# Layer one: interleaving the x·W1 blocks with the edge-table transposes, and reordering the loads and take-start work around them

A Trainium2 kernel in raw Bass, reviewed for correctness before it was run.

## The reference

~~~python
import numpy as np
import jax
import jax.numpy as jnp
def _softmax(x, axis=-1):
    return jax.nn.softmax(x, axis=axis)
def _gelu(x):
    return jax.nn.gelu(x, approximate=True)
def _silu(x):
    return jax.nn.silu(x)
def _sigmoid(x):
    return jax.nn.sigmoid(x)
def _layernorm(x, axis=-1, eps=1e-05):
    m = jnp.mean(x, axis=axis, keepdims=True)
    v = jnp.var(x, axis=axis, keepdims=True)
    return (x - m) / jnp.sqrt(v + eps)
def _scatter_add(tgt, idx, src, axis=0):
    return tgt.at[idx].add(src)
def _segment_sum(src, seg, n):
    return jax.ops.segment_sum(src, seg, n)
kernel_name = 'mk_gnn_ffn_d1_gnn_r8_21ac81'
def setup_inputs(seed: int=0):
    np.random.seed(seed)
    _w = jnp.asarray
    def _rec_inputs():
        import jax
        import jax.numpy as jnp
        _gk = jax.random.key(seed)
        x = -0.0003713 + 1 * jax.random.normal(jax.random.fold_in(_gk, 1), (6250, 256), jnp.float32)
        _s = jax.random.randint(jax.random.fold_in(_gk, 2), (100000,), 0, 6250, jnp.int32)
        _d = jax.random.randint(jax.random.fold_in(_gk, 3), (100000,), 0, 6250, jnp.int32)
        _loop = jnp.arange(6250, dtype=jnp.int32)
        src = jnp.concatenate([_s, _d, _loop])
        dst = jnp.concatenate([_d, _s, _loop])
        _o = jnp.argsort(dst, stable=True)
        src = src[_o]
        dst = dst[_o]
        return (x, src, dst)
    x, src, dst = _rec_inputs()
    def _L0_gnn_setup():
        import jax, jax.numpy as jnp
        import numpy as np
        N_NODES = 6250
        def _gcn_conv(x, W, b, src, dst, n):
            h = x @ W
            loop = jnp.arange(n, dtype=src.dtype)
            src_sl = jnp.concatenate([src, loop])
            dst_sl = jnp.concatenate([dst, loop])
            deg = jax.ops.segment_sum(jnp.ones_like(dst_sl, dtype=h.dtype), dst_sl, num_segments=n)
            dinv = jnp.where(deg > 0, jax.lax.rsqrt(deg), 0.0)
            norm = dinv[src_sl] * dinv[dst_sl]
            msgs = h[src_sl] * norm[:, None]
            out = jax.ops.segment_sum(msgs, dst_sl, num_segments=n)
            return out + b
        key = jax.random.key(seed)
        k0, k1, k2, k3 = jax.random.split(key, 4)
        d = 256
        E = 50000
        scale = 1.0 / np.sqrt(d)
        x = jax.random.normal(k0, (N_NODES, d), dtype=jnp.float32)
        edge_index = jax.random.randint(k1, (2, E), 0, N_NODES, dtype=jnp.int64)
        W1 = jax.random.normal(k2, (d, d), dtype=jnp.float32) * scale
        b1 = jnp.zeros((d,), dtype=jnp.float32)
        W2 = jax.random.normal(k3, (d, d), dtype=jnp.float32) * scale
        b2 = jnp.zeros((d,), dtype=jnp.float32)
        return {'x': x, 'edge_index': edge_index, 'W1': W1, 'b1': b1, 'W2': W2, 'b2': b2}
    _L0_gnn_all = _L0_gnn_setup()
    _L0_gnn_in = {k: v for k, v in _L0_gnn_all.items() if k in ('W1', 'b1', 'W2', 'b2')}
    del _L0_gnn_all
    def _L0_ffn_setup():
        import jax, jax.numpy as jnp
        import numpy as np
        TOP_K = 2
        LN_EPS = 1e-05
        key = jax.random.key(seed)
        ks = jax.random.split(key, 8)
        B, S, D, E, H = (16, 1024, 256, 8, 1024)
        x = jax.random.normal(ks[0], (B, S, D), dtype=jnp.float32)
        Wr = jax.random.normal(ks[1], (D, E), dtype=jnp.float32) * 0.1
        br = jnp.zeros((E,), dtype=jnp.float32)
        ln_g = jnp.ones((E, D), dtype=jnp.float32)
        ln_b = jnp.zeros((E, D), dtype=jnp.float32)
        W1 = jax.random.normal(ks[2], (E, D, H), dtype=jnp.float32) * (1.0 / np.sqrt(D))
        b1 = jnp.zeros((E, H), dtype=jnp.float32)
        W2 = jax.random.normal(ks[3], (E, H, D), dtype=jnp.float32) * (1.0 / np.sqrt(H))
        b2 = jnp.zeros((E, D), dtype=jnp.float32)
        return {'x': x, 'Wr': Wr, 'br': br, 'ln_g': ln_g, 'ln_b': ln_b, 'W1': W1, 'b1': b1, 'W2': W2, 'b2': b2}
    _L0_ffn_all = _L0_ffn_setup()
    _L0_ffn_in = {k: v for k, v in _L0_ffn_all.items() if k in ('Wr', 'br', 'ln_g', 'ln_b', 'W1', 'b1', 'W2', 'b2')}
    del _L0_ffn_all
    return {'x': x, 'src': src, 'dst': dst, 'L0_gnn_W1': _L0_gnn_in['W1'], 'L0_gnn_b1': _L0_gnn_in['b1'], 'L0_gnn_W2': _L0_gnn_in['W2'], 'L0_gnn_b2': _L0_gnn_in['b2'], 'L0_ffn_Wr': _L0_ffn_in['Wr'], 'L0_ffn_br': _L0_ffn_in['br'], 'L0_ffn_ln_g': _L0_ffn_in['ln_g'], 'L0_ffn_ln_b': _L0_ffn_in['ln_b'], 'L0_ffn_W1': _L0_ffn_in['W1'], 'L0_ffn_b1': _L0_ffn_in['b1'], 'L0_ffn_W2': _L0_ffn_in['W2'], 'L0_ffn_b2': _L0_ffn_in['b2']}
def reference(x, src, dst, L0_gnn_W1, L0_gnn_b1, L0_gnn_W2, L0_gnn_b2, L0_ffn_Wr, L0_ffn_br, L0_ffn_ln_g, L0_ffn_ln_b, L0_ffn_W1, L0_ffn_b1, L0_ffn_W2, L0_ffn_b2):
    import jax
    import jax.numpy as jnp
    def _L0_gnn_ref(x, edge_index, W1, b1, W2, b2):
        import jax, jax.numpy as jnp
        import numpy as np
        N_NODES = 6250
        def _gcn_conv(x, W, b, src, dst, n):
            h = x @ W
            loop = jnp.arange(n, dtype=src.dtype)
            src_sl = jnp.concatenate([src, loop])
            dst_sl = jnp.concatenate([dst, loop])
            deg = jax.ops.segment_sum(jnp.ones_like(dst_sl, dtype=h.dtype), dst_sl, num_segments=n)
            dinv = jnp.where(deg > 0, jax.lax.rsqrt(deg), 0.0)
            norm = dinv[src_sl] * dinv[dst_sl]
            msgs = h[src_sl] * norm[:, None]
            out = jax.ops.segment_sum(msgs, dst_sl, num_segments=n)
            return out + b
        src, dst = (edge_index[0], edge_index[1])
        h = _gcn_conv(x, W1, b1, src, dst, N_NODES)
        h = jax.nn.relu(h)
        h = _gcn_conv(h, W2, b2, src, dst, N_NODES)
        h = jax.nn.relu(h)
        return h
    def _L0_ffn_ref(x, Wr, br, ln_g, ln_b, W1, b1, W2, b2):
        import jax, jax.numpy as jnp
        import numpy as np
        TOP_K = 2
        LN_EPS = 1e-05
        B, S, D = x.shape
        N = B * S
        xt = x.reshape(N, D)
        logits = xt @ Wr + br
        probs = jax.nn.softmax(logits, axis=-1)
        top_p, top_idx = jax.lax.top_k(probs, TOP_K)
        weights = top_p / top_p.sum(axis=-1, keepdims=True)
        mu = xt.mean(axis=-1, keepdims=True)
        var = ((xt - mu) ** 2).mean(axis=-1, keepdims=True)
        xn = (xt - mu) * jax.lax.rsqrt(var + LN_EPS)
        xe = xn[None, :, :] * ln_g[:, None, :] + ln_b[:, None, :]
        h = jax.nn.gelu(jnp.einsum('end,edh->enh', xe, W1) + b1[:, None, :], approximate=False)
        y = jnp.einsum('enh,ehd->end', h, W2) + b2[:, None, :]
        y_tok = jnp.transpose(y, (1, 0, 2))
        sel = jnp.take_along_axis(y_tok, top_idx[:, :, None], axis=1)
        out = (weights[:, :, None] * sel).sum(axis=1)
        return out.reshape(B, S, D)
    edge_index = jnp.stack([src, dst])
    x = x + _L0_gnn_ref(_layernorm(x, axis=-1), edge_index, L0_gnn_W1, L0_gnn_b1, L0_gnn_W2, L0_gnn_b2)
    x = x + _L0_ffn_ref(_layernorm(x, axis=-1)[None], L0_ffn_Wr, L0_ffn_br, L0_ffn_ln_g, L0_ffn_ln_b, L0_ffn_W1, L0_ffn_b1, L0_ffn_W2, L0_ffn_b2)[0]
    return x
_drawn_inputs = setup_inputs
def setup_inputs(seed=0):
    import zlib
    import numpy as np
    out = dict(_drawn_inputs(seed))
    spreads = {'L0_gnn_b1': (0.0, 0.1),
     'L0_gnn_b2': (0.0, 0.1),
     'L0_ffn_br': (0.0, 0.1),
     'L0_ffn_ln_g': (1.0, 0.2),
     'L0_ffn_ln_b': (0.0, 0.1),
     'L0_ffn_b1': (0.0, 0.1),
     'L0_ffn_b2': (0.0, 0.1)}
    factors = {}
    for name, (base, spread) in spreads.items():
        noise = np.random.default_rng([zlib.crc32(name.encode()), seed]).standard_normal(out[name].shape)
        drawn = base * np.exp(spread * noise) if base else spread * noise
        out[name] = jnp.asarray(drawn.astype(out[name].dtype))
    for name, factor in factors.items():
        out[name] = (out[name] * factor).astype(out[name].dtype)
    return out
~~~

## The kernel before

This version passed the check below.

Parts that the change does not touch are left out, as marked.

~~~python
from contextlib import ExitStack
import concourse.bass as bass
from concourse import mybir
P = 128
D = 256
KF = D // P
NODES = 6250
BLOCKS = -(-NODES // P)
PAD_NODES = BLOCKS * P
ROWS = PAD_NODES + P
EDGES = 206250
EDGE_TILES = -(-EDGES // P)
WIN = 8
WINS = PAD_NODES // WIN
EDGE_PAD = EDGE_TILES * P + 36 * P
BLOCK_WINS = P // WIN
CELLS = WIN * BLOCKS
ITEMS = EDGES // P + WINS
ITEM_COLS = -(-ITEMS // P)
EXPERTS = 8
HIDDEN = 1024
HB = HIDDEN // P
PAIR = 2 * P
PAIRS = (2 * PAD_NODES + EXPERTS * (PAIR - 1)) // PAIR
TOKEN_TILES = 2 * PAIRS
SLOTS = TOKEN_TILES * P
EPS = 1e-5
SCALE = 64.0
# ... lines 29 to 33 left out
ALU = mybir.AluOpType
ACT = mybir.ActivationFunctionType
AX = mybir.AxisListType
GRP = 13
GROUPS = EDGE_TILES // GRP
DIFFS = 6
HRING = 4
HTURNS = GROUPS // HRING
BANK = 512
RING = 4
U = 7
TURNS = BLOCKS // U
R = BLOCKS
LANES = 7
G = 3
ADJ_TURNS = BLOCKS
ADJ_ITEMS = ADJ_TURNS * R
BANKS = 4
COUNT_SCALE = 0.25
STEP = 2
BANK_ITEMS = 5
SPAN = BANK_ITEMS * STEP
BANKS_ALL = NODES // SPAN
COLS = -(-BANKS_ALL // P)
COL_ITEMS = BANK_ITEMS * P
ALL_ITEMS = COLS * COL_ITEMS
CELLS2 = STEP * BLOCKS
CHUNK = 4 * P
FOLDS = ((0, 2), (2, 4), (4, 5))
LANE_BANKS = 3
RING_BANKS = 4 * LANE_BANKS
SLOTS_R = RING_BANKS * BANK_ITEMS
SEEK_V = 3
FINE_V = 2
X_LOADS = 7
PAD_DST = 1 << 14
DENSE = 40
TAKEN = BLOCKS - DENSE
TAKE_MOST = 35
TAKE_LAST = 31
TAKES = [(g, j) for g in range(TAKEN) for j in range(TAKE_MOST if g < TAKEN - 1 else TAKE_LAST)]
TAKE_RING, TAKE_GROUP = 8, 5
ADJ_HALF, ADJ_RING = (BLOCKS + 1) // 2, 3
TAKE_GROUPS = -(-len(TAKES) // TAKE_GROUP)
TAKE_FROM, TAKE_END = 40, 505
TAKE_AT = [TAKE_FROM + i * (TAKE_END - TAKE_FROM) // len(TAKES) for i in range(len(TAKES))]
BANKS_D = DENSE * P // SPAN
COLS_D = BANKS_D // P
LAST = [(P * (b + 1) - 1) // SPAN for b in range(DENSE)]
FIRST_AT, FIRST_PARTS = 14, 6
assert FIRST_AT > LAST[0] + 1 and FIRST_AT + FIRST_PARTS < LAST[1] + BANKS
LAG_SUM, SUM_PARTS = 2, 10
LAG_COMBINE, LAG_HIGH, LAG_LOW = 12, 15, 28
X_EACH, X_RING = BLOCKS // X_LOADS, 2
XW_FIRST, XW_EACH = 14, 5
XW_LAST = XW_FIRST + (COLS - 1) * XW_EACH
LATE = BLOCKS - XW_LAST
LOW_LATER = 2
COL_BLOCKS = P * SPAN // P
PARTS = 5
ROW = D + EXPERTS
W_COLS = KF * HIDDEN
HELD = 4
W_EVERY = 3
TOP_ENDS = (8, 16, 24, 32, 40, 44, 49)
TOP_MOST = max(e - a for a, e in zip((0,) + TOP_ENDS, TOP_ENDS))
TOP_VALUE = 2048
VALUES = -(-PAD_NODES // TOP_VALUE)
LIST_RING = 4
M = 4
PAIR_TURNS = PAIRS // M
POOL_HOLDS = 3 * M + 3
assert NODES % SPAN == 0 and BLOCKS % X_LOADS == 0 and P % STEP == 0 and COLS + 2 <= X_LOADS
assert KF * HIDDEN == HB * D and TOP_ENDS[-1] == BLOCKS and VALUES * TOKEN_TILES <= BANK
assert W_EVERY * (2 * EXPERTS - 1) + 1 < BLOCKS
assert GROUPS * GRP == EDGE_TILES and HTURNS * HRING == GROUPS and TURNS * U == BLOCKS
assert R % LANES == 0 and G < BANKS and ITEMS <= ADJ_ITEMS and ADJ_ITEMS <= ITEM_COLS * P and PAIR_TURNS * M == PAIRS
PLAN_PARTS, PLAN = [], 0
# ... lines 112 to 115 left out
class Kernel:
# ... lines 117 to 119 left out
    def sb(self, name, shape, dt):
        return self.ctx.enter_context(self.nc.sbuf_tensor(name, shape, dt))
    def dr(self, name, shape, dt):
        return self.nc.dram_tensor(name, shape, dt, kind="Internal").ap()
def local(nc, st):
    def banks(name, shape, dt):
        n = -(-shape[1] // BANK) * BANK
        return st.enter_context(nc.psum_tensor(name, [P, n], dt))[0:shape[0], 0:shape[1]]
    sems = []
    def sem(name):
        sems.append(nc.alloc_semaphore(name))
# ... lines 131 to 135 left out
    return lambda name, shape, dt: st.enter_context(nc.sbuf_tensor(name, shape, dt)), banks, sem
def hold_waits(k, eng, place=0):
    if eng is k.nc.gpsimd:
        last = k.held_pool[:, POOL_HOLDS:]
        eng.tensor_tensor(k.held_pool[:, place:place + 1], last, last, ALU.add)
    else:
        eng.memset(k.held_dve[:], 0.0)
def since(u):
    return RING if u >= RING else U - max(v for v in range(U) if v % RING == u)
def bc(ap, shape):
    return ap.to_broadcast(shape)
def build_constants(k):
# ... lines 148 to 180 left out
    k.rows1_out = k.nc.alloc_semaphore("rows1_out")
    k.adj_in = [k.nc.alloc_semaphore(f"adj_in{q}") for q in range(ADJ_RING)]
# ... lines 183 to 191 left out
ROW_ORDER = [r for n in range(BLOCKS) for r in rows_at(n)]
ROW_PLACE = {r: i for i, r in enumerate(ROW_ORDER)}
DONE = ([a + LAG_SUM + SUM_PARTS - 1 for a in LAST]
        + [max(n for n, (g, j) in zip(TAKE_AT, TAKES) if g == t) for t in range(TAKEN)])
DONE[0] = FIRST_AT + FIRST_PARTS - 1
ENDED = sorted(range(BLOCKS), key=lambda b: (DONE[b], b < DENSE))
PLACE = {b: i for i, b in enumerate(ENDED)}
# ... lines 199 to 202 left out
class Order:
    def __init__(self, taken):
        self.dense = DENSE if taken else BLOCKS
        self.slots = PARTS * self.dense
        done = {b: PARTS * b + PARTS - 1 for b in range(self.dense)}
        self.takes = {}
        begin = PARTS
        for g in range(BLOCKS - self.dense):
            end = PARTS * (1 + (g + 1) * (self.dense - 3) // TAKEN) + 1
            items = [i for i, (t, j) in enumerate(TAKES) if t == g]
            for i in items:
                self.takes[i] = begin + (i - items[0]) * (end + 1 - begin) // len(items)
            begin, done[self.dense + g] = end + 1, self.takes[items[-1]]
        self.blocks = sorted(done, key=lambda b: done[b])
        self.place = {b: i for i, b in enumerate(self.blocks)}
# ... lines 218 to 227 left out
def in_pairs(eng, total, turn):
# ... lines 229 to 231 left out
    with eng.Fori(0, (total - peeled) // 2) as n:
        if peeled == 3:
            turn(2 * n + 3, 1, n + 2, False)
            turn(2 * n + 4, 0, n + 3, False)
        else:
            turn(2 * n + 2, 0, n + 2, False)
            turn(2 * n + 3, 1, n + 2, False)
# ... lines 239 to 249 left out
def build_layer_one(k, gst):
    nc = k.nc
    own = lambda name, shape, dt: gst.enter_context(nc.sbuf_tensor(name, shape, dt))
# ... lines 253 to 255 left out
    with ExitStack() as st:
# ... lines 257 to 337 left out
        ps = st.enter_context(nc.psum_tensor("mp", [P, BANKS * BANK], fp32))
# ... lines 339 to 356 left out
        chunk_in = [sem(f"m_chunk{c}") for c in range(COLS)]
        got = [sem(f"m_got{c}") for c in range(COLS)]
        stored = [sem(f"m_stored{q}") for q in range(2)]
        block = st.enter_context(nc.Block())
# ... lines 361 to 375 left out
        def halves(ap):
            return ap.rearrange("p (c n) -> p c n", c=KF)
        def xw_between(c):
            return range(XW_FIRST + (c - 1) * XW_EACH, XW_FIRST + c * XW_EACH)
        def at_lag(n, lag):
            return [b for b in ENDED if DONE[b] + lag == n]
        def copies(c):
            return 2 * len(FOLDS) * (c + 1) if c < COLS_D else 2 * len(FOLDS) * COLS_D + len(FOLDS)
        def ps_sum(b):
            return ps_o[b % 2] if b < DENSE else ps_x[(b - DENSE) % 2]
        STEPS = max(DONE) + LAG_LOW + 1
        @block.sync
        def _(sp):
# ... lines 389 to 393 left out
                sp.dma_start(xs[:, g * X_EACH:(g + 1) * X_EACH, :].rearrange("p b d -> p (b d)").rearrange("p (c n) -> p c n", c=KF),
                             k.io["x_turned"][:, o:o + n].rearrange("(c p) n -> p c n", p=P)).then_inc(xt_in[g], 16)
            def load_x(g):
                n = X_EACH
                if g >= X_RING:
                    sp.wait_ge(norm_ready, (g - X_RING + 1) * X_EACH)
                sp.dma_start(x_bufs[g % X_RING][:, 0:n, :],
                             k.io["x"][g * n * P:(g + 1) * n * P, :].rearrange("(b p) d -> p b d", p=P)).then_inc(x_in[g], 16)
            load_turned(0)
            load_x(0)
            load_turned(1)
            load_x(1)
            sp.wait_ge(first_ready, 1)
            load_turned(2)
            load_x(2)
            sp.wait_ge(got[0], 16 * BANK_ITEMS)
            load_turned(3)
            load_x(3)
            sp.wait_ge(got[1], 16 * BANK_ITEMS)
            load_x(4)
            sp.wait_ge(got[2], 16 * BANK_ITEMS)
            load_turned(4)
            load_x(5)
            load_x(6)
            sp.wait_ge(got[3], 16 * BANK_ITEMS)
            load_turned(5)
            load_turned(6)
            sp.dma_start(brow[:], k.io["L0_gnn_b1"][None, :].to_broadcast([P, D])).then_inc(b_in, 16)
            for g in range(X_LOADS):
                sp.wait_ge(xt_in[g], 16)
            sp.wait_ge(b_in, 16)
            def together():
                n = BLOCKS // X_LOADS
                for g in range(X_LOADS):
                    sp.wait_ge(lo_done, max(ROW_PLACE[r] for r in range(g * n, (g + 1) * n)) + 1)
                    sp.dma_start(k.rows_d[0][g * n * P:(g + 1) * n * P, :].rearrange("(b p) d -> p b d", p=P),
                                 k.rows[0][:, g * n:(g + 1) * n, :]).then_inc(rows0_out, 16)
                for n in range(STEPS):
                    for b in range(DENSE):
                        if LAST[b] + 1 == n:
                            sp.wait_ge(looped, b + 1)
                            sp.dma_start(k.adj[b], counts[:, b % 2].rearrange("p h d -> p (h d)")).then_inc(stored[b % 2], 16)
                    if n == BANKS_D:
                        sp.wait_ge(bank_done, BANKS_D)
                        sp.wait_ge(stored[0], 16)
                        sp.wait_ge(stored[1], 16)
                        for m in range(ADJ_RING):
                            load_adj(k, sp, m)
# ... lines 442 to 450 left out
        def _(pool):
# ... lines 452 to 464 left out
            for c in range(COLS):
                pool.wait_ge(tiles_ready, 1 if c < SEEK_V else 2)
                pool.indirect_dma_start(
                    out=chunk[:, c, :], out_offset=None, in_=k.io["dst"].rearrange("(t e) -> t e", e=P),
                    in_offset=bass.IndirectOffsetOnAxis(ap=tile_i[:, c:c + 1], axis=0)).then_inc(chunk_in[c], 16)
            for c in range(COLS):
                pool.wait_ge(first_ready, c + 1)
                for j in range(BANK_ITEMS):
                    start = bass.IndirectOffsetOnAxis(ap=first_i[:, c, j:j + 1], axis=0)
                    pool.indirect_dma_start(out=edges[:, c, j, :], out_offset=None, in_=k.io["edges"], in_offset=start).then_inc(got[c], 16)
            pool.wait_ge(starts_ready, 2)
            for g in range(TAKEN):
# ... lines 477 to 489 left out
            def together():
                takes = iter(range(len(TAKES)))
                i = next(takes)
                for n in range(STEPS):
# ... lines 494 to 496 left out
                    if n == TAKE_FROM - 12:
                        pool.wait_ge(norm_ready, BLOCKS)
                        pool.wait_ge(rows0_out, 16 * X_LOADS)
                        pool.wait_ge(take_ready, 2)
                    while i is not None and n >= (TAKE_FROM - 12 if i < TAKE_RING else TAKE_AT[i - TAKE_RING]):
                        take(i)
                        i = next(takes, None)
# ... lines 504 to 506 left out
        def _(dve):
            count = [0]
            def link(ins):
                count[0] += 1
                ins.then_inc(step, 1)
                dve.wait_ge(step, count[0])
            def loads(*gs):
                for g in gs:
                    dve.wait_ge(x_in[g], 16)
# ... lines 516 to 568 left out
            def table(c):
                dve.wait_ge(got[c], 16 * BANK_ITEMS)
                shape = [P, BANK_ITEMS, P]
                nc.vector.tensor_tensor(code[:, c], rows_d[:, c, :, 0:P], bc(aim[:, c, :, None], shape), ALU.subtract)
# ... lines 573 to 577 left out
                nc.vector.scalar_tensor_tensor(code[:, c], code[:, c], float(BLOCKS), edges_h, ALU.mult, ALU.add).then_inc(codes_ready, 1)
            def begin():
                dve.wait_ge(starts_sum, 1)
                link(nc.vector.tensor_copy(starts[:, 0:TAKEN], ps_starts))
# ... lines 582 to 585 left out
                nc.vector.tensor_scalar(over, over, TAKE_MOST * P + 0.5, None, ALU.is_gt)
            def compare(c):
                items = slice(c * COL_ITEMS, (c + 1) * COL_ITEMS)
                dve.wait_ge(t_copied, copies(c))
                nc.vector.tensor_scalar(below[:, items], edge_cell[:, items, 0], CELLS2 - 0.5, None, ALU.is_lt).then_inc(below_ready, 1)
            loads(0)
            refine(0)
            refine(1)
            turners()
            loads(1)
            refine(2)
            refine(3)
            table(0)
            loads(2)
            table(1)
            compare(0)
            refine(4)
            loads(3)
            table(2)
            compare(1)
            loads(4)
            table(3)
            compare(2)
            begin()
            loads(5)
            table(4)
            link(nc.vector.tensor_tensor(long[:, 0:COLS * BANK_ITEMS].rearrange("p (c j) -> p c j", j=BANK_ITEMS),
                                         rows_d[:, :, :, P], aim_end[:], ALU.is_lt))
            nc.vector.tensor_reduce(long_any[:], long[:], AX.X, ALU.max).then_inc(long_ready, 1)
            compare(3)
            loads(6)
            dve.wait_ge(norm_ready, BLOCKS)
            for b in range(BLOCKS):
                nc.vector.bn_aggr(mv[:, b, :], stats[:, b, :]).then_inc(var_ready, 1)
            compare(4)
            dve.wait_ge(long_done, 1)
            nc.vector.tensor_scalar(k.fits[:], ps_l, 0.5, None, ALU.is_lt).then_inc(fits_ready, 1)
            dve.wait_ge(le_ready, 1)
            counted = ps_n.rearrange("p (c j t) -> p c j t", j=BANK_ITEMS, t=STEP)
            link(nc.vector.tensor_scalar(deg[:, :, :, 0], counted[:, :, :, 0], -0.5, 0.5 * P, ALU.mult, ALU.add))
            link(nc.vector.tensor_tensor(deg[:, :, :, 1], counted[:, :, :, 1], deg[:, :, :, 0], ALU.subtract))
            dve.wait_ge(turn_ready, 2)
            shape = [P, COLS, SPAN, COL_BLOCKS]
            nc.vector.tensor_tensor(spread.rearrange("p r c b -> p c r b"),
                                    bc(deg[:].rearrange("p c j t -> p c (j t)")[:, :, :, None], shape),
                                    bc(in_block[:, None, :, :], shape), ALU.mult).then_inc(deg_ready, 1)
            def lows(rows):
                for r in rows:
                    dve.wait_ge(hi_done, ROW_PLACE[r] + 1)
                    src = turned(r) if r < XW_LAST else halves(ps_late(r))
                    nc.vector.scalar_tensor_tensor(halves(k.rows[0][:, r, D:2 * D]), src, scale_in[:, r:r + 1],
                                                   halves(k.rows[0][:, r, 0:D]), ALU.mult, ALU.subtract).then_inc(lo_done, 1)
            def combine(b):
                i = PLACE[b]
# ... lines 640 to 656 left out
            def takes():
                nc.vector.tensor_copy(k.take_src[:], taken.rearrange("p g j k -> p (g j) k")[:, 0:len(TAKES), 0]).then_inc(take_ready, 1)
                for g in range(TAKEN):
                    n = TAKE_MOST if g < TAKEN - 1 else TAKE_LAST
                    a = g * TAKE_MOST
                    coded = nc.vector.tensor_tensor(k.take_lane[:, a:a + n, :], bc(taken[:, g, 0:n, 1:2], [P, n, 2]),
                                                    bc(take_base[:, g:g + 1, None], [P, n, 2]), ALU.subtract)
                coded.then_inc(take_ready, 1)
            def take_one_hots(h, a, m):
                if h >= 2:
                    dve.wait_ge(take_used, (h - 1) * TAKE_GROUP)
                else:
                    dve.wait_ge(take_ready, 2)
                o = h % 2 * TAKE_GROUP
# ... lines 671 to 674 left out
            def together():
                dve.wait_ge(b_in, 16)
                for n in range(STEPS):
# ... lines 678 to 696 left out
                        link(nc.vector.reciprocal(inv[:], root[:]))
                        nc.vector.scalar_tensor_tensor(scale_in[:], inv[:], SCALE, rstd[:], ALU.mult, ALU.mult).then_inc(dinv_ready, 1)
                        nc.vector.tensor_scalar(k.dinv_in[:], inv[:], SCALE, None, ALU.mult).then_inc(dinv_ready, 1)
                        nc.vector.tensor_scalar(k.dinv_out[:, 0:DENSE], inv[:, 0:DENSE], 1.0 / (SCALE * COUNT_SCALE), None, ALU.mult)
                        nc.vector.tensor_scalar(k.dinv_out[:, DENSE:], inv[:, DENSE:], 1.0 / SCALE, None, ALU.mult).then_inc(dinv_ready, 1)
                    if n == 1:
                        dve.wait_ge(dinv_ready, 3)
                    if n == 4:
                        dve.wait_ge(taken_in, 16 * TAKEN)
                        takes()
                    lows(rows_at(n - LOW_LATER))
                    for b in at_lag(n, LAG_COMBINE):
                        combine(b)
                    for b in at_lag(n, LAG_LOW):
                        low_half(b)
                    for h, a, m in take_groups():
                        if n == (TAKE_FROM - 14 + 4 * h if h < 2 else TAKE_AT[a - TAKE_GROUP - 1] + 1):
                            take_one_hots(h, a, m)
            dve.wait_ge(fits_ready, 1)
            choose(k, nc.vector, together)
        @block.tensor
        def _(pe):
            def turn(c):
                if c < COLS_D:
                    pe.wait_ge(lanes_ready, c + 1)
                for f, (j0, j1) in enumerate(FOLDS):
                    n = c * len(FOLDS) + f
                    if n >= 2:
                        pe.wait_ge(t_copied, 2 * min(n - 1, COLS_D * len(FOLDS)) + max(n - 1 - COLS_D * len(FOLDS), 0))
                    for j in range(j0, j1 if c < COLS_D else j0):
                        nc.tensor.transpose(ps_x[n % 2][:, (j - j0) * P:(j - j0 + 1) * P], lanes[:, c, j, :], k.ident[:])
                    if f == 0:
                        pe.wait_ge(codes_ready, c + 1)
                    for j in range(j0, j1):
                        mm = nc.tensor.transpose(ps_x[n % 2][:, D + (j - j0) * P:D + (j - j0 + 1) * P], code[:, c, j, :], k.ident[:])
                    mm.then_inc(t_done, 1)
            def count_below(c):
                pe.wait_ge(signed_ready, c + 1)
                pe.wait_ge(below_ready, c + 1)
                for t, src in enumerate((signed, below)):
                    per = src[:, c * COL_ITEMS:(c + 1) * COL_ITEMS].rearrange("p (w j) -> p w j", j=BANK_ITEMS)
                    for j in range(BANK_ITEMS):
                        at = c * SPAN + j * STEP + t
                        mm = nc.tensor.matmul(ps_n[:, at:at + 1], per[:, :, j], one_h[:], start=True, stop=True)
                return mm
            def weigh(*blocks):
                for b in blocks:
                    pe.wait_ge(xt_in[b // X_EACH], 16)
                    if b >= 2:
                        pe.wait_ge(xw_ready, b - 1)
                    for c in range(KF):
                        mm = nc.tensor.matmul(ps_o[b % 2][:, 0:D], turned(b)[:, c, :], w[:, c, :], start=c == 0, stop=c == KF - 1)
                    mm.then_inc(xw_done, 1)
            pe.wait_ge(ones_done, 1)
            pe.wait_ge(w_in, 16)
            for c in range(KF):
                mm = nc.tensor.matmul(ps_x[0][:, 0:D], k.ones[:], w[:, c, :], start=c == 0, stop=c == KF - 1)
            mm.then_inc(w_summed, 1)
            pe.wait_ge(io_done, 8)
            pe.wait_ge(w_ready, 1)
            weigh(*range(0, XW_FIRST))
            turn(0)
            for c in range(1, COLS):
                weigh(*xw_between(c))
                turn(c)
                count_below(c - 1)
                if c == 3:
                    pe.wait_ge(valued, TAKEN)
                    nc.tensor.matmul(ps_starts, k.ones[:], start_val[:], start=True, stop=True).then_inc(starts_sum, 1)
            pe.wait_ge(long_ready, 1)
            nc.tensor.matmul(ps_l, long_any[:], k.ones[:, 0:1], start=True, stop=True).then_inc(long_done, 1)
            count_below(COLS - 1).then_inc(le_ready, 1)
            pe.wait_ge(deg_ready, 1)
            pe.wait_ge(xw_ready, XW_LAST)
            for r in range(SPAN):
                mm = nc.tensor.matmul(ps_o[0][:, 0:COLS * COL_BLOCKS], to_lane[:, r, :], spread[:, r].rearrange("p c b -> p (c b)"),
                                      start=r == 0, stop=r == SPAN - 1)
            mm.then_inc(deg_t_done, 1)
            def weigh_late(b):
                pe.wait_ge(xt_in[b // X_EACH], 16)
                if b >= XW_LAST + 3:
                    pe.wait_ge(lo_done, ROW_PLACE[b - 3] + 1)
                for c in range(KF):
                    mm = nc.tensor.matmul(ps_late(b), turned(b)[:, c, :], w[:, c, :], start=c == 0, stop=c == KF - 1)
                mm.then_inc(xw_done, 1)
            def sum_part(b, part, parts):
                q = b % 2
                order = [s for s in ROW_ORDER if s != b] + [b]
                if part == 0:
                    if b >= 2:
                        pe.wait_ge(agg_ready, PLACE[b - 2] + 1)
                    pe.wait_ge(emptied, LAST[b] + 1)
                if b == 0:
                    pe.wait_ge(lo_done, ROW_PLACE[order[(part + 1) * BLOCKS // parts - 1]] + 1 if part < parts - 1 else BLOCKS)
                for i in range(part * BLOCKS // parts, (part + 1) * BLOCKS // parts):
                    s = order[i]
# ... lines 793 to 836 left out
        def _(act):
# ... lines 838 to 846 left out
            act.wait_ge(signs, COLS - SEEK_V)
            def refine(c):
                act.wait_ge(chunk_in[c], 16)
                for j in range(FINE_V, BANK_ITEMS):
                    o = (j - FINE_V) * CHUNK
                    if c:
                        act.wait_ge(fine, (BANK_ITEMS - FINE_V) * (c - 1) + j - FINE_V + 1)
                    nc.scalar.activation(junk_a[:, o:o + CHUNK], chunk[:, c, :], ACT.Sign, bias=aim_neg[:, c, j:j + 1],
                                         accum_out=over[:, c, j - FINE_V:j - FINE_V + 1]).then_inc(fine, 1)
            def keep(*blocks):
                for b in blocks:
                    act.wait_ge(xw_done, b + 1)
                    nc.scalar.activation(turned(b), halves(ps_o[b % 2][:, 0:D]), ACT.Copy).then_inc(xw_ready, 1)
            refine(0)
            refine(1)
            keep(0, 1)
            refine(2)
            keep(2, 3)
            refine(3)
            keep(4, 5)
            refine(4)
            keep(*range(6, XW_FIRST))
            for c in range(COLS):
                if c == 3:
                    act.wait_ge(io_done, 8)
                    act.wait_ge(first_ready, COLS)
                    for g in range(TAKEN):
                        a, o = divmod((DENSE + g) * P, P * SPAN)
                        part, j = o // SPAN, o % SPAN // STEP
                        nc.scalar.activation(start_val[:, g:g + 1], first[:, a, j:j + 1], ACT.Copy,
                                             scale=k.ident[:, part:part + 1]).then_inc(valued, 1)
                if c:
                    keep(*xw_between(c))
                for f, (j0, j1) in enumerate(FOLDS):
                    n = c * len(FOLDS) + f
                    act.wait_ge(t_done, n + 1)
                    shape = [P, P, j1 - j0, 2]
                    for o, table in ((0, edge_lane), (D, edge_cell))[0 if c < COLS_D else 1:]:
                        nc.scalar.activation(
                            table[:, c * COL_ITEMS:(c + 1) * COL_ITEMS, :].rearrange("p (w j) t -> p w j t", j=BANK_ITEMS)[:, :, j0:j1, :],
                            bc(ps_x[n % 2][:, o:o + (j1 - j0) * P].rearrange("p (j w) -> p w j", w=P)[:, :, :, None], shape),
                            ACT.Copy).then_inc(t_copied, 1)
                act.wait_ge(t_copied, copies(c))
                items = slice(c * COL_ITEMS, (c + 1) * COL_ITEMS)
                nc.scalar.activation(signed[:, items], edge_cell[:, items, 0], ACT.Sign, bias=limit_neg[:]).then_inc(signed_ready, 1)
            nc.scalar.activation(root_warm[:], k.ones[:, 0:1], ACT.Sqrt)
            act.wait_ge(var_ready, BLOCKS)
            nc.scalar.activation(rstd[:], mv[:, :, 1], ACT.Sqrt, bias=k.eps[:]).then_inc(std_done, 1)
            act.wait_ge(deg_t_done, 1)
            nc.scalar.activation(root[:], ps_o[0][:, 0:BLOCKS], ACT.Sqrt, bias=k.ones[:, 0:1]).then_inc(rooted, 1)
            def empty(n):
                act.wait_ge(bank_done, n + 1)
                items = bank(n)[:, 0:BANK_ITEMS * CELLS2].rearrange("p (a h d) -> p h a d", a=BANK_ITEMS, d=STEP)
                first_dst = n * SPAN
                for b in dst_blocks(n):
                    q = b % 2
                    if b >= 2 and b * P >= first_dst:
                        act.wait_ge(stored[q], 16 * (b // 2))
                        act.wait_ge(summed, PLACE[b - 2] + 1)
                    lo, hi = max(b * P, first_dst), min((b + 1) * P, first_dst + SPAN)
                    last = nc.scalar.activation(
                        counts[:, q, :, lo - b * P:hi - b * P].rearrange("p h (a d) -> p h a d", d=STEP),
                        items[:, :, (lo - first_dst) // STEP:(hi - first_dst) // STEP, :], ACT.Copy, scale=COUNT_SCALE)
                last.then_inc(emptied, 1)
            def together():
                for n in range(STEPS):
                    if n < BANKS_D:
                        empty(n)
                    if n == 1:
                        act.wait_ge(dinv_ready, 1)
                    for r in rows_at(n):
                        if r >= XW_LAST:
                            act.wait_ge(xw_done, r + 1)
                        if r == XW_LAST + 8:
                            act.wait_ge(take_ready, 2)
                        nc.scalar.activation(halves(k.rows[0][:, r, 0:D]), turned(r) if r < XW_LAST else halves(ps_late(r)), ACT.Copy,
                                             scale=scale_in[:, r:r + 1]).then_inc(hi_done, 1)
                    for b in at_lag(n, LAG_HIGH):
# ... lines 925 to 928 left out
def build_general_tables(k, gst):
    nc = k.nc
    own = lambda name, shape, dt: gst.enter_context(nc.sbuf_tensor(name, shape, dt))
# ... lines 932 to 937 left out
    with ExitStack() as st:
# ... lines 939 to 983 left out
        diff_used = sem("t_diff_used")
        got = [sem(f"t_got{i}") for i in range(4)]
        block = st.enter_context(nc.Block())
        @block.sync
# ... lines 988 to 1002 left out
        def _(dve):
            def apart():
# ... lines 1005 to 1066 left out
                for c in range(ITEM_COLS):
                    s = c % 4
                    dve.wait_ge(got[s], 32 * (c // 4 + 1))
                    if c >= 4:
                        dve.wait_ge(t_done, 2 * (c - 3))
# ... lines 1072 to 1117 left out
        def _(pool):
            def apart():
# ... lines 1120 to 1125 left out
                for c in range(ITEM_COLS):
                    if c >= 4:
                        pool.wait_ge(cell_ready, c - 3)
                    for rows, name in ((rows_s, "src"), (rows_d, "dst")):
                        pool.indirect_dma_start(
                            out=rows[:, c % 4, :], out_offset=None, in_=k.io[name].rearrange("(t e) -> t e", e=P),
                            in_offset=bass.IndirectOffsetOnAxis(ap=tile_i[:, c:c + 1], axis=0)).then_inc(got[c % 4], 16)
            apart()
        @block.tensor
# ... lines 1135 to 1205 left out
def build_general_adjacency(k):
    nc = k.nc
    with ExitStack() as st:
# ... lines 1209 to 1215 left out
        ps = st.enter_context(nc.psum_tensor("jp", [P, BANKS * BANK], fp32))
# ... lines 1217 to 1315 left out
def build_general_layer(k):
    nc = k.nc
    with ExitStack() as st:
# ... lines 1319 to 1334 left out
        WEIGHTS = 32
# ... lines 1336 to 1425 left out
def build_layer_two(k):
# ... lines 1427 to 1429 left out
    with ExitStack() as st:
# ... lines 1431 to 1489 left out
        STEPS = 2
        WEIGHTS = 32
        LOADS = 2 * EXPERTS
        FIRST_OUT = 2 * HELD
# ... lines 1494 to 1500 left out
        def ps_sum(o, b):
            return ps_o[b % 2] if b < o.dense else ps_g[(b - o.dense) % 2]
        def choose_order(eng, program):
            choose(k, eng, lambda: program(orders[0]), lambda: program(orders[1]))
# ... lines 1505 to 1509 left out
        def _(pool):
            def load(i):
                name, inner_n = ("L0_ffn_W1", HIDDEN) if i % 2 == 0 else ("L0_ffn_W2", D)
                pool.dma_start(raw[:].rearrange("p (c n) -> p c n", n=inner_n),
                               k.io[name][i // 2].rearrange("(c p) n -> p c n", p=P)).then_inc(raw_in, 16)
# ... lines 1515 to 1544 left out
            def program(o):
                for slot in range(o.end):
                    for i in o.takes:
                        if slot == (0 if i < TAKE_RING else o.takes[i - TAKE_RING] + 1):
                            take(i)
                    for i in places(o.done, slot - 6):
# ... lines 1551 to 1560 left out
        def _(sp):
# ... lines 1562 to 1579 left out
            def program(o):
# ... lines 1581 to 1587 left out
                for slot in range(o.end):
# ... lines 1589 to 1591 left out
                    for i in range(BLOCKS):
                        if slot == (0 if i < 2 else o.product[i - 2] + 3):
                            load_x(i)
            choose_order(nc.sync, program)
        @block.tensor
        def _(pe):
# ... lines 1598 to 1629 left out
            def product(b):
                pe.wait_ge(agg_copied, b + 1)
                if b:
                    pe.wait_ge(pre_ready, b)
                else:
                    pe.wait_ge(w_in, WEIGHTS)
                for c in range(KF):
# ... lines 1637 to 1704 left out
        def _(dve):
# ... lines 1706 to 1738 left out
            def logits(o, i):
                dve.wait_ge(xn_ready, i + 1)
                if i == 0:
                    dve.wait_ge(wr_in, 32)
                else:
                    dve.wait_ge(logit, i)
                for e in range(EXPERTS):
                    out = junk[:, e, :] if e < EXPERTS - 2 else pre[:, e % 2, :]
                    dot = nc.vector.scalar_tensor_tensor(out, xn[:, i % 2, :], 1.0, wr[:, e, :], ALU.mult, ALU.mult,
                                                         accum_out=k.logits[:, o.blocks[i], e:e + 1])
# ... lines 1749 to 1753 left out
            def choose_two(o, n):
# ... lines 1755 to 1761 left out
                for c in range(2):
                    src = k.logits[:, bs, :] if c == 0 else rest[:, 0:m, :]
                    link(nc.vector.tensor_reduce(best[:, c, bs], src, AX.X, ALU.max))
                    link(nc.vector.tensor_tensor(inner[:, 0:m, :], src, bc(best[:, c, bs, None], full), ALU.is_equal))
# ... lines 1766 to 1773 left out
                nc.vector.tensor_tensor(k.both[:, bs, :], k.hot[:, 0, bs, :], k.hot[:, 1, bs, :], ALU.add)
            def weigh(o, n):
                a, e = begins[n], TOP_ENDS[n]
                m, bs = e - a, slice(a, e)
# ... lines 1778 to 1798 left out
            def program(o):
# ... lines 1800 to 1820 left out
                for slot in range(o.end):
                    for i in places(o.done, slot - 1):
                        combine(o, i)
                    for h, a, m in take_groups():
                        if o.takes and slot == (0 if h < 2 else o.takes[a - TAKE_GROUP - 1] + 1):
                            take_one_hots(h, a, m)
                    for i in places(o.done, slot - 1):
# ... lines 1828 to 1835 left out
                    for n in range(len(TOP_ENDS)):
                        if slot == o.product[last_of(o, n)] + 2:
                            choose_two(o, n)
                        if slot == o.product[last_of(o, n)] + 4:
                            weigh(o, n)
            choose_order(nc.vector, program)
def build_routing(k, kst):
    nc = k.nc
    NE = BLOCKS * EXPERTS
    k.b2 = kst.enter_context(nc.sbuf_tensor("b2", [P, EXPERTS, D], fp32))
    with ExitStack() as st:
# ... lines 1847 to 1854 left out
        ends = sb("o_ends", [P, EXPERTS], fp32)
        begin = sb("o_begin", [P, EXPERTS], fp32)
        slot_f = sb("o_slot_f", [P, 2, BLOCKS], fp32)
        slot = sb("o_slot", [P, 2, BLOCKS], i32)
# ... lines 1859 to 1883 left out
        def _(dve):
# ... lines 1885 to 1901 left out
            link(nc.vector.tensor_tensor_scan(ends[:], ones[:, 0:EXPERTS], tiles[:], 0.0, ALU.mult, ALU.add))
            link(nc.vector.tensor_tensor(begin[:], ends[:], tiles[:], ALU.subtract))
            link(nc.vector.tensor_scalar(begin[:], begin[:], float(PAIR), None, ALU.mult))
            link(nc.vector.tensor_tensor(cum[:], cum[:], tot[:], ALU.subtract))
            link(nc.vector.tensor_tensor(cum[:], cum[:], bc(begin[:, :, None], [P, EXPERTS, BLOCKS]), ALU.add))
            link(nc.vector.tensor_tensor(inner[:], ps_in[:].rearrange("p (b e) -> p b e", e=EXPERTS),
                                         cum[:].rearrange("p e b -> p b e"), ALU.add))
# ... lines 1909 to 1964 left out
def build_experts(k):
    nc = k.nc
    SPLITS = ((0, 0), (0, 1), (1, 0))
    HBANKS = HB * PAIR // BANK
    PER_BANK = HB // HBANKS
    YR = 4
    with ExitStack() as st:
# ... lines 1972 to 1983 left out
        ps_y = [pb(f"fp_y{s}", [P, D], fp32) for s in range(2)]
        got = [sem(f"f_got{i}") for i in range(2 * M)]
        staged, to_staged, x_t, x_aff, gated, x_hi, x_lo, up, act_done, h_hi, h_lo, down, y_done, y_ready, added = (
            sem("f_" + x) for x in ("staged", "to", "x_t", "x_aff", "gated", "x_hi", "x_lo", "up", "act", "h_hi", "h_lo", "down",
# ... lines 1988 to 2004 left out
        def _(pool):
# ... lines 2006 to 2008 left out
            def gathers(m):
                for i in (2 * m, 2 * m + 1):
                    pool.indirect_dma_start(
                        out=xg[:, i, :], out_offset=None, in_=k.xn_rows,
                        in_offset=bass.IndirectOffsetOnAxis(ap=stage[:, i:i + 1], axis=0)).then_inc(got[i], 16)
            def additions(n, m, begun):
                for s in range(2):
# ... lines 2016 to 2023 left out
            def turn(n, first, last):
                if not last:
                    for i in range(2 * M):
                        pool.wait_ge(got[i], n * 16 + 16)
                    hold_waits(k, nc.gpsimd, 0)
                    stage_tokens(n + 1)
# ... lines 2030 to 2051 left out
        def _(pe):
            regs = [nc.tensor.alloc_register(f"f_pe{m}") for m in range(M + 1)]
            def transposes(n, m, begun):
                for s in range(2):
                    i = (2 * m + s) % (2 * M)
                    pe.wait_ge(got[i], n * 16 + (32 if m == M else 16))
                    if begun:
                        pe.wait_ge(x_aff, done(n, m, s, 1))
# ... lines 2060 to 2142 left out
        def _(dve):
            regs = [nc.vector.alloc_register(f"f_dve{m}") for m in range(M + 2)]
            def split(n, m, ex, begun):
                q = m % 2
                for s in range(2):
                    i = (2 * m + s) % (2 * M)
                    part = slice(s * P, (s + 1) * P)
                    src = x32[:, s, :].rearrange("p (c n) -> p c n", c=KF)
                    dve.wait_ge(got[i], n * 16 + (32 if m == M else 16))
                    nc.vector.tensor_copy(k.slot_gate[:, bass.ds(tile(n, m, s), 1)],
                                          xg[:, i, bass.ds(ex + D, 1)]).then_inc(gated, 1)
# ... lines 2154 to 2194 left out
def build(nc, io):
    with ExitStack() as ctx:
# ... lines 2197 to 2208 left out
        with ExitStack() as kst:
            half = [P, HELD, 4 * W_COLS]
            held = kst.enter_context(nc.sbuf_tensor("w_held", half, fp16))
# ... lines 2212 to 2214 left out
            kst.enter_context(nc.sbuf_tensor("w_back", half, fp16))
            build_routing(k, kst)
            build_experts(k)
_INS = ["x", "src", "dst", "L0_gnn_W1", "L0_gnn_b1", "L0_gnn_W2", "L0_gnn_b2", "L0_ffn_Wr", "L0_ffn_br",
        "L0_ffn_ln_g", "L0_ffn_ln_b", "L0_ffn_W1", "L0_ffn_b1", "L0_ffn_W2", "L0_ffn_b2"]
def kernel(**inputs):
# ... lines 2221 to 2235 left out
    for n, a in arrays.items():
        ins[f"in_{n}_dram"] = a
        io[n] = nc.dram_tensor(f"in_{n}_dram", a.shape, _mybir.dt.from_np(a.dtype), kind="ExternalInput").ap()
    io["out"] = nc.dram_tensor("out_0_dram", (ROWS, D), _mybir.dt.float32, kind="ExternalOutput").ap()
# ... lines 2240 to 2243 left out
~~~

## The change

The change spreads the early x·W1 products more evenly over the lead-in of layer one. Seventeen blocks run up front. Four more then go beside the transposes of each column but the last: two before the third fold and two after it, on TensorE and ScalarE alike. The take-start sum and its VectorE consumer `begin()` move one column later so that they no longer hold up the last edge table. The later x loads are paced behind the edge gathers.

~~~diff
--- before.py
+++ after.py
@@ -84,9 +84,9 @@
 assert FIRST_AT > LAST[0] + 1 and FIRST_AT + FIRST_PARTS < LAST[1] + BANKS
 LAG_SUM, SUM_PARTS = 2, 10
 LAG_COMBINE, LAG_HIGH, LAG_LOW = 12, 15, 28
 X_EACH, X_RING = BLOCKS // X_LOADS, 2
-XW_FIRST, XW_EACH = 14, 5
+XW_FIRST, XW_EACH = 17, 4
 XW_LAST = XW_FIRST + (COLS - 1) * XW_EACH
 LATE = BLOCKS - XW_LAST
 LOW_LATER = 2
 COL_BLOCKS = P * SPAN // P
@@ -413,10 +413,11 @@
             load_x(4)
             sp.wait_ge(got[2], 16 * BANK_ITEMS)
             load_turned(4)
             load_x(5)
+            sp.wait_ge(got[3], 16 * BANK_ITEMS)
             load_x(6)
-            sp.wait_ge(got[3], 16 * BANK_ITEMS)
+            sp.wait_ge(got[4], 16 * BANK_ITEMS)
             load_turned(5)
             load_turned(6)
             sp.dma_start(brow[:], k.io["L0_gnn_b1"][None, :].to_broadcast([P, D])).then_inc(b_in, 16)
             for g in range(X_LOADS):
@@ -605,16 +606,16 @@
             compare(1)
             loads(4)
             table(3)
             compare(2)
-            begin()
             loads(5)
             table(4)
             link(nc.vector.tensor_tensor(long[:, 0:COLS * BANK_ITEMS].rearrange("p (c j) -> p c j", j=BANK_ITEMS),
                                          rows_d[:, :, :, P], aim_end[:], ALU.is_lt))
             nc.vector.tensor_reduce(long_any[:], long[:], AX.X, ALU.max).then_inc(long_ready, 1)
+            loads(6)
             compare(3)
-            loads(6)
+            begin()
             dve.wait_ge(norm_ready, BLOCKS)
             for b in range(BLOCKS):
                 nc.vector.bn_aggr(mv[:, b, :], stats[:, b, :]).then_inc(var_ready, 1)
             compare(4)
@@ -716,12 +717,15 @@
             choose(k, nc.vector, together)
         @block.tensor
         def _(pe):
             def turn(c):
+                beside = list(xw_between(c + 1)) if c + 1 < COLS else []
                 if c < COLS_D:
                     pe.wait_ge(lanes_ready, c + 1)
                 for f, (j0, j1) in enumerate(FOLDS):
                     n = c * len(FOLDS) + f
+                    if f == 2:
+                        weigh(*beside[0:2])
                     if n >= 2:
                         pe.wait_ge(t_copied, 2 * min(n - 1, COLS_D * len(FOLDS)) + max(n - 1 - COLS_D * len(FOLDS), 0))
                     for j in range(j0, j1 if c < COLS_D else j0):
                         nc.tensor.transpose(ps_x[n % 2][:, (j - j0) * P:(j - j0 + 1) * P], lanes[:, c, j, :], k.ident[:])
@@ -729,8 +733,9 @@
                         pe.wait_ge(codes_ready, c + 1)
                     for j in range(j0, j1):
                         mm = nc.tensor.transpose(ps_x[n % 2][:, D + (j - j0) * P:D + (j - j0 + 1) * P], code[:, c, j, :], k.ident[:])
                     mm.then_inc(t_done, 1)
+                weigh(*beside[2:])
             def count_below(c):
                 pe.wait_ge(signed_ready, c + 1)
                 pe.wait_ge(below_ready, c + 1)
                 for t, src in enumerate((signed, below)):
@@ -756,12 +761,11 @@
             pe.wait_ge(w_ready, 1)
             weigh(*range(0, XW_FIRST))
             turn(0)
             for c in range(1, COLS):
-                weigh(*xw_between(c))
                 turn(c)
                 count_below(c - 1)
-                if c == 3:
+                if c == 4:
                     pe.wait_ge(valued, TAKEN)
                     nc.tensor.matmul(ps_starts, k.ones[:], start_val[:], start=True, stop=True).then_inc(starts_sum, 1)
             pe.wait_ge(long_ready, 1)
             nc.tensor.matmul(ps_l, long_any[:], k.ones[:, 0:1], start=True, stop=True).then_inc(long_done, 1)
@@ -866,20 +870,21 @@
             keep(4, 5)
             refine(4)
             keep(*range(6, XW_FIRST))
             for c in range(COLS):
-                if c == 3:
+                beside = list(xw_between(c + 1)) if c + 1 < COLS else []
+                if c == 4:
                     act.wait_ge(io_done, 8)
                     act.wait_ge(first_ready, COLS)
                     for g in range(TAKEN):
                         a, o = divmod((DENSE + g) * P, P * SPAN)
                         part, j = o // SPAN, o % SPAN // STEP
                         nc.scalar.activation(start_val[:, g:g + 1], first[:, a, j:j + 1], ACT.Copy,
                                              scale=k.ident[:, part:part + 1]).then_inc(valued, 1)
-                if c:
-                    keep(*xw_between(c))
                 for f, (j0, j1) in enumerate(FOLDS):
                     n = c * len(FOLDS) + f
+                    if f == 2:
+                        keep(*beside[0:2])
                     act.wait_ge(t_done, n + 1)
                     shape = [P, P, j1 - j0, 2]
                     for o, table in ((0, edge_lane), (D, edge_cell))[0 if c < COLS_D else 1:]:
                         nc.scalar.activation(
@@ -888,8 +893,9 @@
                             ACT.Copy).then_inc(t_copied, 1)
                 act.wait_ge(t_copied, copies(c))
                 items = slice(c * COL_ITEMS, (c + 1) * COL_ITEMS)
                 nc.scalar.activation(signed[:, items], edge_cell[:, items, 0], ACT.Sign, bias=limit_neg[:]).then_inc(signed_ready, 1)
+                keep(*beside[2:])
             nc.scalar.activation(root_warm[:], k.ones[:, 0:1], ACT.Sqrt)
             act.wait_ge(var_ready, BLOCKS)
             nc.scalar.activation(rstd[:], mv[:, :, 1], ACT.Sqrt, bias=k.eps[:]).then_inc(std_done, 1)
             act.wait_ge(deg_t_done, 1)
~~~

## The check

The check is the build for the chip, then a run in the instruction-level simulator with its race detector on. The run must end, and the outputs must be finite and agree with the reference within bounds. The ways it can end:

A. it passes
B. a data race: two accesses to the same memory (SBUF, PSUM or DRAM) that nothing orders, a PSUM bank conflict among them
C. a semaphore race: a wait that different increments can meet, or an increment or clear that is not ordered with a wait and can change what the wait sees
D. deadlock or hang: instructions wait on each other for ever, whether the build finds the cycle, the simulator stops, or the run times out
E. NaN or inf turns up in an output or on the way
F. wrong values: finite, but they differ from the reference by more than the check allows
G. a read of memory that was never written or still holds another tile's data, or an access out of bounds
H. the build refuses the kernel: no space, an operand or instruction that the hardware rules do not allow, or a check of the builder such as low-precision accumulation
I. the chip stops the program with an error

## The review, before the run

**Block counts.** COLS = 5, so `XW_LAST` is 17 + 4·4 = 33 and `LATE` is 16. The `beside` lists are 17–20, 21–24, 25–28, 29–32 and then empty. TensorE and ScalarE walk the same sequence, with 33 `xw_done` and 33 `xw_ready`. `pe.wait_ge(xw_ready, XW_LAST)` still covers `ps_o[0]` before the degree matmul.

**Interleave, deadlock.** In `turn(0)`, `weigh(17)` needs `keep(15)` and `weigh(18)` needs `keep(16)`, both before ScalarE's column loop. `weigh(19)` and `weigh(20)` need `keep(17)` and `keep(18)`, which ScalarE runs before waiting for fold 2. `weigh(21)` and `weigh(22)` need `keep(19)` and `keep(20)`, which follow `signed` of column 0. Later columns repeat this. Each `ps_o[b % 2]` is rewritten only after `xw_ready >= b - 1`. The `t_copied` thresholds are unchanged.

**Loads.**
- The first 17 blocks now need `xt_in[2]`, issued after `first_ready` 1.
- Blocks 21–27 need group 3, issued after `got[0]`. Blocks 28–32 need group 4, issued after `got[2]`.
- `load_x(6)` needs `norm_ready` 35, which is `loads(4)`. That needs `compare(1)` and hence `turn(1)`, whose groups are already loaded.
- `got[4]` needs `refine(4)`, which needs `compare(0)`. There is no cycle.

**Take starts.** `starts_sum` now follows `turn(4)` and `count_below(3)`. Those need `table(4)` and `compare(3)`, both before `begin()` on VectorE. `valued` comes at the head of ScalarE's column 4. This does not hang.

**PSUM around `begin()`.** Previously VectorE read `ps_starts` before it raised `long_ready`. Now `long_ready` comes first, so the `ps_l` matmul may run while VectorE copies `ps_starts`. This is a collision only if both lie in one bank, by the Trainium skill's PSUM page. The placement is not shown. `count_below(4)` is ordered by `below_ready` 5, which follows `begin()`.

**Least trusted place: `long`.** The comparison writes only `long[:, 0:COLS * BANK_ITEMS]`, columns 0–24. The next instruction reduces all of it: `nc.vector.tensor_reduce(long_any[:], long[:], AX.X, ALU.max)`. The explicit slice means that `long` has further columns and that something else fills them.

The candidate is the end of `begin()`: `nc.vector.tensor_scalar(over, over, TAKE_MOST * P + 0.5, None, ALU.is_gt)`. There `over` is used bare, as a view. ScalarE's `over[:, c, ...]` is a three-dimensional tensor, so this is a local name. Its result feeds no visible consumer or semaphore.

A test for "this block has more edges than its takes can hold" belongs in the `fits` decision, and `long_any` → `ps_l` → `k.fits` is that path. The hidden lines of `begin()` very probably set `over` to the tail of `long`.

In the old order `begin()` ran before the reduction and the tail was written. In the new order `loads(5)`, `table(4)`, the comparison and the reduction all run first. `begin()` comes after `compare(3)`, so the reduction reads a tail that nothing has written.

The simulator fills such bytes with NaN, and the reduction reads them. The overflow test is lost as well.

Two things could rescue it: an early memset of `long`, or a simulator that tolerates the NaN. Neither of these is visible.

The fault could be reported as NaN on the way or as an uninitialised read. Because the simulator marks unwritten bytes with NaN, the NaN is the likelier first report.

**Numerics.** The products and their operands are unchanged; only the split between kept and late blocks moves by one.

**Unseen dependencies.** `rows_at` and `ps_late` depend on `XW_LAST` and `LATE`. The visible ring wait `ROW_PLACE[b - 3]` is generic.

Chances: A 13%, B 8%, C 1%, D 4%, E 41%, F 2%, G 29%, H 1%, I 1%.

Forecast: E

## The result

The version read memory that it had not written, or went out of bounds.

~~~text
RuntimeError: Attempt to read data for sbuf tensor m_long (id: 57) accessed memory that's partially uninitialized
~~~

## The repair

A later version passed the same check. Against the failing version:

~~~diff
--- before.py
+++ after.py
@@ -603,24 +603,24 @@
             refine(4)
             loads(3)
             table(2)
             compare(1)
             loads(4)
             table(3)
             compare(2)
             loads(5)
             table(4)
+            loads(6)
+            compare(3)
+            begin()
             link(nc.vector.tensor_tensor(long[:, 0:COLS * BANK_ITEMS].rearrange("p (c j) -> p c j", j=BANK_ITEMS),
                                          rows_d[:, :, :, P], aim_end[:], ALU.is_lt))
             nc.vector.tensor_reduce(long_any[:], long[:], AX.X, ALU.max).then_inc(long_ready, 1)
-            loads(6)
-            compare(3)
-            begin()
             dve.wait_ge(norm_ready, BLOCKS)
             for b in range(BLOCKS):
                 nc.vector.bn_aggr(mv[:, b, :], stats[:, b, :]).then_inc(var_ready, 1)
             compare(4)
             dve.wait_ge(long_done, 1)
             nc.vector.tensor_scalar(k.fits[:], ps_l, 0.5, None, ALU.is_lt).then_inc(fits_ready, 1)
             dve.wait_ge(le_ready, 1)
             counted = ps_n.rearrange("p (c j t) -> p c j t", j=BANK_ITEMS, t=STEP)
             link(nc.vector.tensor_scalar(deg[:, :, :, 0], counted[:, :, :, 0], -0.5, 0.5 * P, ALU.mult, ALU.add))
~~~

## Which parts matter

Each of these was run through the same check:

- only the part of the repair at lines 612 to 612 (from `link(nc.vector.tensor_tensor(long[:, 0:COLS * BANK_ITEMS].rearrange("p`) of the failing version: read memory that it had not written, or went out of bounds ("RuntimeError: Attempt to read data for sbuf tensor m_oh_cell_52 (id: 77) accessed memory that's uninitialized")
- only the part of the repair at lines 615 to 617 (from `loads(6)`) of the failing version: read memory that it had not written, or went out of bounds, as before

## Why

**The fault.** VectorE reduces a tensor whose tail has not yet been written. Two instructions matter. The first is `link(nc.vector.tensor_tensor(long[:, 0:COLS * BANK_ITEMS]...`, which writes only 5 × 5 = 25 columns, 0 to 24. The second is `nc.vector.tensor_reduce(long_any[:], long[:], AX.X, ALU.max)`, which reads every column of `long`.

The remaining columns must come from somewhere else. The order in the version that passed shows where. There, `begin()` ran before the reduction, while `compare(3)` and `loads(6)` already ran after it. The change left `loads(5)` and `table(4)` ahead of the reduction and moved `begin()` behind it. So `begin()` is the VectorE step that used to precede the reduction and no longer does.

Its last line, `nc.vector.tensor_scalar(over, over, TAKE_MOST * P + 0.5, None, ALU.is_gt)`, very probably works on a view of that tail. The definition of `over` there is among the lines left out.

In the failing order the comparison fills columns 0 to 24, and the reduction then reads all of `m_long`. The simulator stops that read with "accessed memory that's partially uninitialized". "Partially" fits 25 written columns and an unwritten tail.

**The repair.** It inserts `loads(6)`, `compare(3)` and `begin()` ahead of the `long` comparison and deletes the three lines from behind the reduction. The tail is then written before it is read. This is a cure, because the overflow test from `begin()` again reaches `long_any`, `ps_l` and `k.fits`.

`compare(3)` has to travel with `begin()`. On TensorE, `count_below(3)` stands before the matmul that increments `starts_sum`, and it waits for `below_ready` 4, which `compare(3)` raises. `begin()` waits for `starts_sum` and so would never get past that wait if it stood before `compare(3)` (not run). No visible line needs `loads(6)` there.

**The parts.**
- The insertion alone runs the three calls twice. The complaint about `m_long` is gone, and another appears for `m_oh_cell_52`.
- A likely account of the second complaint is the count. `compare(0)` to `compare(2)` give three increments of `below_ready`, and two runs of `compare(3)` give five. `count_below(4)` waits for `below_ready` to reach 5, so it can read column 4 of `below` before `compare(4)` writes it. That `m_oh_cell_52` is the tensor behind `below` is not shown.
- The deletion alone fails as before. `begin()` then never runs, so the tail is never written.

Both halves are therefore needed. The insertion supplies the missing write, and the deletion keeps the calls single.

**Not involved, as far as the runs show.** The passing version keeps the new `XW_FIRST, XW_EACH`, the interleaved `weigh` and `keep` calls, the new `got[3]` and `got[4]` waits, and the move from `c == 3` to `c == 4`. None of these needed to change back.

**Not settled.** The width of the tail is not shown. The review's other worry, a bank conflict between `ps_l` and `ps_starts`, was never tested. The repair restores the old order there too, since `long_ready` again follows `begin()`.

## On a chip

By the code, yes: the maximum would take in whatever the tail bytes held, and the overflow result of `begin()` would come too late to count. Stale large values would turn `k.fits` off without need, and stale small ones could leave it on for a graph whose blocks exceed the limit of `TAKE_MOST * P`. No run on a chip is shown.

## The review in hindsight

The review named the cause exactly: the partial write of `long`, the full-width reduction, and `begin()` moved behind it. It chose E instead of G.

The step that went wrong is "Because the simulator marks unwritten bytes with NaN, the NaN is the likelier first report." It assumed that the read goes through and that the NaN is caught later. The tool checks the read itself, so the reduction is refused before it yields any value. The first event in program order was a read of unwritten columns, which is case G by its own wording.

The review's "very probably" for the link between `begin()` and the tail was fair, since the definition of `over` is not shown. The order in the earlier version supports the same link. `begin()` was the only VectorE call that the change carried from before the reduction to after it, so any missing VectorE write had to come from there. That comparison does not rule out an early memset of `long` among the lines left out, so the review was right to list it as a possible rescue.

## What to carry to other kernels

When a call is moved within one engine's program, list what it writes and find the first reader of each piece. The order of calls on one engine decides which writes a later read can see, even where no semaphore marks the dependency. Order alone is not enough on a chip: the Trainium skill's page "VectorE: DVE Perf Modes" reports stale reads between two consecutive VectorE instructions with no semaphore between them. A sliced write followed by a whole-tensor read means that another writer must come first, so find it and check that it still does. When calls that increment semaphores are moved, remove the old copies: a second run of such a call shifts every later count. In this simulator an unwritten operand can be refused at the read, before any NaN appears.
